# A change to a kernel

A Trainium2 kernel in raw Bass. Each change is traced through the code before it is run; then its result is given, and at the end why.

## The kernel

This version passes the check below. Parts that the changes do not touch are left out, as marked.

~~~python
import concourse.bass as bass
from concourse import mybir
from contextlib import ExitStack
F32 = mybir.dt.float32
F32R = mybir.dt.float32r
BF16 = mybir.dt.bfloat16
U8 = mybir.dt.uint8
ALU = mybir.AluOpType
ACT = mybir.ActivationFunctionType
AX = mybir.AxisListType.X
P = 128
B, T, D = 8, 64, 256
NT = B * T
TT = NT // P
DC = D // P
# ... lines 16 to 20 left out
def bc(ap, axis, n):
    v = ap.unsqueeze(axis)
    shape = list(v.shape)
    shape[axis] = n
    return v.broadcast_to(shape)
# ... lines 26 to 35 left out
    def step(ins, wait=True):
# ... lines 37 to 42 left out
    def __init__(self, nc, ctx):
        self.nc, self.ctx, self.sems = nc, ctx, []
        self.x = self.sb("resid", [P, TT, D])
        self.xn = self.sb("xn", [P, TT, D])
        self.xnT = self.sb("xnT", [P, DC, NT])
        self.ident = self.sb("ident", [P, P])
        self.stats = self.sb("stats", [P, TT, 6])
        self.meanvar = self.sb("meanvar", [P, TT, 2])
        self.vareps = self.sb("vareps", [P, TT])
        self.std = self.sb("std", [P, TT])
        self.rstd = self.sb("rstd", [P, TT])
        self.newton = self.sb("newton", [P, TT])
        self.psum = ctx.enter_context(nc.psum_tensor("ps", [P, 4096], F32))
        self.ps = [self.psum[:, 1024 * i:1024 * i + 1024] for i in range(4)]
    def sb(self, name, shape, dt=F32, ctx=None):
        return (ctx or self.ctx).enter_context(self.nc.sbuf_tensor(name, shape, dt))
    def sem(self, name):
        s = self.nc.alloc_semaphore(name=name)
        self.sems.append(s)
        return s
    def retire_sems(self):
        old, self.sems = self.sems, []
        return old
    def warm(self, bank, count):
        for _ in range(count):
# ... lines 68 to 71 left out
    def __init__(self, core, tag):
        self.c = core
        self.var = core.sem(tag + "_ln_var")
        self.std = core.sem(tag + "_ln_std")
        self.xn = core.sem(tag + "_xn_ready")
        self.xnT_psum = core.sem(tag + "_xnT_psum")
        self.xnT = core.sem(tag + "_xnT_ready")
    def vector_stats(self, step, src, first=0):
# ... lines 80 to 84 left out
    def vector_norm(self, eng, step, src, dst, eps, ready, first=0):
# ... lines 86 to 99 left out
    def vector(self, eng, step, first=0):
# ... lines 101 to 135 left out
        last = nc.tensor.matmul(out, a[i], b[j], start=start and n == 0, stop=stop and n == 2,
                                skip_group_check=skip)
    return last
def xattn0(core, x_d, ctxT_d, maskT_d, wqT_d, wkvT_d, woT_d, nbias_d):
    nc = core.nc
    H, HD = 16, 16
    HC = P // HD
    RT, HR = 4, 2
    NU, NP = 4, 4
# ... lines 145 to 148 left out
        sb = lambda name, shape, dt=F32: core.sb("a_" + name, shape, dt, ctx)
        sem = lambda name: core.sem("a_" + name)
        wq = sb("wq", [P, DC, D])
# ... lines 152 to 174 left out
        x_in, wk_in, wv_in, w_in, const = sem("x_in"), sem("wk_in"), sem("wv_in"), sem("w_in"), sem("const")
# ... lines 176 to 185 left out
        o_ready, y_psum, x_out = sem("o_ready"), sem("y_psum"), sem("x_out")
        split_count = lambda b, c: 2 * DC + DC * (b - 1) + c + 1
        norm = Norm(core, "a")
        ident, x = core.ident, core.x
# ... lines 190 to 192 left out
        block = ctx.enter_context(nc.Block())
# ... lines 194 to 542 left out
def memory0(core, a):
# ... lines 544 to 548 left out
    with ExitStack() as ctx:
        sb = lambda name, shape, dt=F32: core.sb("b_" + name, shape, dt, ctx)
        sem = lambda name: core.sem("b_" + name)
        wB, wC, wout = sb("wB", [P, DC, D]), sb("wC", [P, DC, D]), sb("wout", [P, DC, D])
        wdt1, wdt2, bdt1 = sb("wdt1", [P, DC, RANK]), sb("wdt2", [RANK + 1, D]), sb("bdt1", [RANK, 1])
        rows = sb("rows", [P, 3, D])
# ... lines 555 to 566 left out
        base = sb("base", [P, TT, D])
        dt_in, e_in, b_in, c_in, o_in = sem("dt_in"), sem("e_in"), sem("b_in"), sem("c_in"), sem("o_in")
        rows_in, omega_ready = sem("rows_in"), sem("omega_ready")
        const, rows_ready, pool_step, dve_step = sem("const"), sem("rows_ready"), sem("pool_step"), sem("dve_step")
# ... lines 571 to 577 left out
        y_psum, base_ready, x_out = sem("y_psum"), sem("base_ready"), sem("x_out")
        norm = Norm(core, "b")
        x, xn, xnT = core.x, core.xn, core.xnT
        part = lambda v, h: v[:, 2 * h:2 * h + 2, :]
        sums = lambda i, h: core.bank(i + h).rearrange("p (j d) -> p j d", d=D)
        block = ctx.enter_context(nc.Block())
        @block.sync
        def _(sp):
            for dst, src in ((skip, "D"), (omega, "omega_base")):
                sp.dma_start(dst[:], a["L0_attn_" + src].partition_broadcast(P)).then_inc(e_in, 16)
            sp.dma_start(wdt1[:], a["L0_attn_W_dt1"].rearrange("(c p) o -> p c o", p=P)).then_inc(dt_in, 16)
            sp.dma_start(wdt2[0:RANK, :], a["L0_attn_W_dt2"]).then_inc(dt_in, 16)
            sp.dma_start(wdt2[RANK:RANK + 1, :], a["L0_attn_b_dt2"].partition_broadcast(1)).then_inc(dt_in, 16)
            sp.dma_start(bdt1[:], a["L0_attn_b_dt1"]).then_inc(dt_in, 16)
            for i, src in enumerate(("B", "C", "out")):
                sp.dma_start(rows[:, i, :], a["L0_attn_b_" + src].partition_broadcast(P)).then_inc(rows_in, 16)
            for w, src, done in ((wB, "B", b_in), (wC, "C", c_in), (wout, "out", o_in)):
                sp.dma_start(w[:], a["L0_attn_W_" + src].rearrange("(c p) o -> p c o", p=P)).then_inc(done, 16)
# ... lines 596 to 773 left out
class Gate:
    def __init__(self, core, ctx, tag, top, scale):
        self.c, self.top, self.scale, self.tag = core, top, scale, tag
        sb = lambda name, shape: core.sb(tag + name, shape, F32, ctx)
        self.rw, self.rb = sb("_gate_w", [P, DC, E]), sb("_gate_b", [P, E])
        self.tri = sb("_gate_tri", [P, E, E])
        self.mx, self.sm = sb("_gate_max", [P, TT]), sb("_gate_sum", [P, TT])
        self.p, self.w = sb("_gate_p", [P, TT, E]), sb("_gate_wt", [P, TT, E])
        self.gt, self.eq = sb("_gate_gt", [P, TT, E, E]), sb("_gate_eq", [P, TT, E, E])
        self.rank = sb("_gate_rank", [P, TT, E])
        self.wT = sb("_gate_wT", [E, NT])
        sem = lambda name: core.sem(tag + "_gate_" + name)
        self.inn, self.const = sem("in"), sem("const")
        self.logits, self.shifted, self.exp = sem("logits"), sem("shifted"), sem("exp")
        self.weights, self.wT_psum, self.wT_ready = sem("weights"), sem("wT_psum"), sem("wT_ready")
    def sync(self, sp, w, b):
        sp.dma_start(self.rw[:], w.rearrange("(c p) e -> p c e", p=P)).then_inc(self.inn, 16)
        sp.dma_start(self.rb[:], b.partition_broadcast(P)).then_inc(self.inn, 16)
    def gpsimd(self, step):
        g = self.c.nc.gpsimd
        step(g.memset(self.tri[:], 1.0))
        g.affine_select(out=self.tri[:], in_=self.tri[:], compare_op=ALU.is_gt, fill=0.0, base=0,
                        pattern=[[1, E], [-1, E]], channel_multiplier=0).then_inc(self.const, 1)
    def vector(self, dve, step):
        V = self.c.nc.vector
# ... lines 799 to 818 left out
        last = V.scalar_tensor_tensor(w[:], self.rank[:], float(self.top), p[:], ALU.is_lt, ALU.mult)
# ... lines 820 to 829 left out
        A = self.c.nc.scalar
# ... lines 831 to 840 left out
class Experts:
    LAG, RH, RG = 2, 4, 4
    def __init__(self, core, ctx, tag, gate, hidden, func, in_ready, in_count):
        self.c, self.tag, self.gate, self.func = core, tag, gate, func
        self.F, self.NF = hidden, hidden // P
        self.in_ready, self.in_count = in_ready, in_count
        sb = lambda name, shape, dt=F32: core.sb(tag + name, shape, dt, ctx)
        NF, HF = self.NF, self.NF // 2
        self.HF = HF
        self.w1 = [sb(f"_w1_{i}", [P, DC, HF * P]) for i in range(2)]
# ... lines 851 to 853 left out
        self.b1, self.b2 = sb("_b1", [P, E, NF]), sb("_b2", [E, D])
# ... lines 855 to 857 left out
        sem = lambda name: core.sem(tag + "_" + name)
# ... lines 859 to 870 left out
    def load(self, sp, e, i, w1_d, w2_d):
        rows = self.HF * P
# ... lines 873 to 887 left out
    def sync(self, sp, w1_d, w2_d):
        with sp.Fori(1, E) as e:
            for i in (0, 2, 1, 3):
                sp.wait_ge(self.hi[i], e)
                sp.wait_ge(self.lo[i], e)
                self.load(sp, e, i, w1_d, w2_d)
# ... lines 894 to 900 left out
    def gpsimd(self, pool):
        def body(e):
            self.low(pool, e, 0)
            self.low(pool, e, 2)
            self.low(pool, e, 1)
            self.low(pool, e, 3)
        with pool.Fori(1, E) as e:
            body(e)
    def wait_slot(self, engine, sem, e, f, ring):
        wait_if_positive(engine, sem, self.NF * e + f + 1 - ring)
    def high(self, act, e, i):
        raw, (hi, _) = self.parts()[i]
        NF, HF = self.NF, self.HF
# ... lines 914 to 920 left out
    def scalar(self, act, inT):
        A, NF = self.c.nc.scalar, self.NF
# ... lines 923 to 945 left out
        V, x = self.c.nc.vector, self.c.x
# ... lines 947 to 982 left out
    def tensor(self, pe):
        t, NF, HF = self.c.nc.tensor, self.NF, self.HF
        def first(e, f):
# ... lines 986 to 1032 left out
class Mixture:
    def __init__(self, core, ctx, tag, top, hidden, func, scale, in_ready, weights):
        self.c, self.tag = core, tag
        self.rw, self.rb, self.w1, self.b1, self.w2, self.b2 = weights
        self.gate = Gate(core, ctx, tag, top, scale)
        self.experts = Experts(core, ctx, tag, self.gate, hidden, func, in_ready, DC)
        self.pool_step, self.dve_step = core.sem(tag + "_pool_step"), core.sem(tag + "_dve_step")
# ... lines 1040 to 1050 left out
            def _(sp):
                self.experts.sync(sp, self.w1, self.w2)
            @block.gpsimd
            def _(pool):
                self.c.nc.clear_and_free_semaphores(finished)
                self.experts.gpsimd(pool)
            @block.scalar
            def _(act):
                if norm:
                    norm.scalar(act)
                self.experts.scalar(act, inT)
            @block.vector
            def _(dve):
                step = stepper(dve, self.dve_step)
                if norm:
                    norm.vector(dve, step)
                self.experts.vector(dve, step, inT)
            @block.tensor
            def _(pe):
                if norm:
                    norm.tensor(pe)
                self.gate.tensor_logits(pe, inT)
                self.experts.tensor(pe)
                self.c.warm(0, 5)
def ffn0(core, a):
    nc = core.nc
    finished = core.retire_sems()
    H, HD = 16, 8
    HP = H // 2
    ROWS = 32
    HR = ROWS // HD
    NR = P // ROWS
    with ExitStack() as ctx:
        sem = lambda name: core.sem("c_" + name)
        mlaT = core.sb("c_mlaT", [P, DC, NT], F32, ctx)
        mlaT_ready = sem("mlaT_ready")
        mixture = Mixture(core, ctx, "d", 2, 4 * P, ACT.Gelu, 0.3, mlaT_ready,
                          [a["L0_ffn_" + n] for n in ("router_w", "router_b", "w1", "b1", "w2", "b2")])
        norm = Norm(core, "c")
        x, xn, xnT = core.x, core.xn, core.xnT
        with ExitStack() as inner:
            sb = lambda name, shape, dt=F32: core.sb("c_" + name, shape, dt, inner)
            wq, wk, wv = (sb(n, [P, DC, P]) for n in ("wq", "wk", "wv"))
# ... lines 1094 to 1104 left out
            const, pool_step, dve_step = sem("const"), sem("pool_step"), sem("dve_step")
# ... lines 1106 to 1117 left out
            def _(sp):
                for dst, src, done in ((wk, a["L0_ffn_k_w"], k_in), (wq, a["L0_ffn_q_w"], q_in),
                                       (wv, a["L0_ffn_v_w"], v_in)):
                    sp.dma_start(dst[:], src.rearrange("(c p) o -> p c o", p=P)).then_inc(done, 16)
                for dst, src, done in ((bk, "k_b", k_in), (bq, "q_b", q_in), (bv, "v_b", o_in), (bo, "o_b", o_in)):
                    sp.dma_start(dst[:], a["L0_ffn_" + src]).then_inc(done, 16)
                sp.dma_start(wo[:], a["L0_ffn_o_w"][0:P, :]).then_inc(o_in, 16)
                mixture.prepare_sync(sp)
            @block.gpsimd
            def _(pool):
# ... lines 1128 to 1130 left out
                step(g.affine_select(out=headmask[:], in_=headmask[:], compare_op=ALU.is_ge, fill=0.0,
                                     base=0, pattern=[[-HD, H]], channel_multiplier=1))
                step(g.affine_select(out=headmask[:], in_=headmask[:], compare_op=ALU.is_ge, fill=0.0,
                                     base=HD - 1, pattern=[[HD, H]], channel_multiplier=-1))
# ... lines 1135 to 1228 left out
            def _(pe):
# ... lines 1230 to 1241 left out
                def scores(j):
# ... lines 1243 to 1245 left out
                    for second, tiles in enumerate((((0, 0), (0, 2), (1, 1), (1, 3)), ((0, 1), (0, 3), (1, 0), (1, 2)))):
                        if second == 1:
                            pe.wait_ge(s_first, NR * (j + 1))
                        for g, r in tiles:
                            b, rows = 2 * j + g, slice(ROWS * r, ROWS * r + ROWS)
# ... lines 1251 to 1279 left out
                def turn(j):
# ... lines 1281 to 1283 left out
                    t.transpose(core.bank(7)[:, j * P:(j + 1) * P], ao[:, j, :, :].rearrange("p h d -> p (h d)"),
                                core.ident[:]).then_inc(oT_psum, 1)
# ... lines 1286 to 1294 left out
                project(2, wk).then_inc(k_psum, 1)
                pe.wait_ge(q_in, 32)
                project(3, wq).then_inc(q_psum, 1)
# ... lines 1298 to 1317 left out
                output(0)
# ... lines 1319 to 1325 stand in the diff
    NG = HP // 2
    x, xn, xnT = core.x, core.xn, core.xnT
    with ExitStack() as ctx:
        qc = core.sb("e_qc", [P, DC, B, H * T], F32, ctx)
# ... lines 1330 to 1342 left out
        norm = Norm(core, "e")
# ... lines 1344 to 1353 left out
        def act_queries(b, half):
            cols = slice(HALF * P * half, HALF * P * (half + 1))
            nc.scalar.copy(qb[0][:, :, cols], queries_of(b, half)).then_inc(qb_hi, 1)
# ... lines 1357 to 1393 left out
            last.then_inc(s_psum, 1)
# ... lines 1395 to 1401 stand in the diff
            q_psum, q_hi, q_lo = sem("q_psum"), sem("q_hi"), sem("q_lo")
# ... lines 1403 to 1405 left out
            EARLY = 22
            @block.sync
            def _(sp):
                sp.dma_start(wq[:], a["L1_xattn_w_q"].rearrange("(c p) o -> p c o", p=P)).then_inc(wq_in, 16)
                sp.dma_start(wk[:], a["L1_xattn_w_k"].rearrange("(p r) d -> r p d", r=P)).then_inc(wk_in, 16)
                load_features(sp, 0)
                load_keys(sp, 0)
            @block.gpsimd
            def _(pool):
                nc.clear_and_free_semaphores(finished)
                for i in range(2):
                    pool.wait_ge(wk_hi, i + 1)
                    ps = slice(HALF * i, HALF * (i + 1))
                    nc.gpsimd.tensor_tensor(wk2[1][:, ps, :], wk[:, ps, :], wk2[0][:, ps, :].bitcast(F32),
                                            ALU.subtract).then_inc(wk_lo, 1)
                pool_features(pool, 0)
# ... lines 1422 to 1425 left out
            def _(act):
                def high(p):
                    act.wait_ge(q_psum, p + 1)
                    nc.scalar.copy(q2[0][:, p, :], core.bank(2 + p % 2)).then_inc(q_hi, 1)
# ... lines 1430 to 1452 left out
            def _(dve):
                norm.vector(dve, stepper(dve, dve_step), TT)
                for p in range(HP):
                    dve.wait_ge(q_hi, p + 1)
                    nc.vector.tensor_tensor(q2[1][:, p, :], core.bank(2 + p % 2), q2[0][:, p, :].bitcast(F32),
                                            ALU.subtract).then_inc(q_lo, 1)
                for half in range(2):
                    for u in range(H * half + 1, H * (half + 1), 2):
                        dve.wait_ge(c_psum, u + 1)
                        nc.vector.tensor_scalar(into(u), core.bank(4 + u % NB).rearrange("p (b q) -> p b q", b=B),
                                                HD ** -0.5, None, ALU.mult).then_inc(c_dve, 1)
                        if u == EARLY + 1:
                            dve_maximum(dve, 0, 0)
                        if u == EARLY + 7:
                            dve_divide(dve, 0, 0)
                    dve.wait_ge(c_dve, HP * (half + 1))
                    dve_queries(dve, 0, half)
            @block.tensor
            def _(pe):
                def unit(u):
# ... lines 1473 to 1476 left out
                    rows = slice(HD * (h % 2), HD * (h % 2) + HD)
# ... lines 1478 to 1496 left out
        with ExitStack() as inner:
# ... lines 1498 to 1508 left out
            y_psum, x_out, x_stats = sem("y_psum"), sem("x_out"), sem("x_stats")
            block = inner.enter_context(nc.Block())
            @block.sync
            def _(sp):
                for b in range(1, B):
                    sp.wait_ge(t_hi, 2 * b)
                    sp.wait_ge(t_lo, 4 * b)
                    load_features(sp, b)
                    sp.wait_ge(n_hi, 2 * b)
                    sp.wait_ge(n_lo, 4 * b)
# ... lines 1519 to 1526 stand in the diff
                        pool.wait_ge(n_hi, 2 * b + i // 2 + 1)
                        nc.gpsimd.tensor_tensor(cN[1][:, ks, :], raw[:, ks, :], cN[0][:, ks, :].bitcast(F32),
                                                ALU.subtract).then_inc(n_lo, 1)
                keys(0)
                with pool.Fori(1, B) as b:
                    pool_features(pool, b)
                    keys(b)
                pool.wait_ge(wo_hi, 1)
                nc.gpsimd.tensor_tensor(wo2[1], wo[:], wo2[0].bitcast(F32), ALU.subtract).then_inc(wo_lo, 1)
            @block.scalar
            def _(act):
                def context_features(b):
                    act.wait_ge(t_in, 16 * b + 16)
                    wait_if_positive(act, s_psum, HP * b)
                    for c in range(DC):
                        nc.scalar.copy(cT[0][:, c, :], rawT[:, c, :]).then_inc(t_hi, 1)
                def context_keys(b):
                    act.wait_ge(n_in, 16 * b + 16)
                    wait_if_positive(act, o_psum, HP * b)
                    for i in range(2):
                        ks = slice(KT // 2 * i, KT // 2 * (i + 1))
                        nc.scalar.copy(cN[0][:, ks, :], raw[:, ks, :]).then_inc(n_hi, 1)
# ... lines 1549 to 1732 left out
def attn1(core, a, mixture):
    nc = core.nc
    H, HD = 8, 64
    HC = H * HD // P
    EPS = 1e-6
    Y_BANKS = (0, 1, 6, 7)
    x, xn, xnT = core.x, core.xn, core.xnT
    with ExitStack() as ctx:
        sb = lambda name, shape, dt=F32: core.sb("h_" + name, shape, dt, ctx)
        sem = lambda name: core.sem("h_" + name)
        wq, wk, wv = (sb(n, [P, DC, H * HD]) for n in ("wq", "wk", "wv"))
# ... lines 1744 to 1756 left out
        w_in, const, pool_step, dve_step = sem("w_in"), sem("const"), sem("pool_step"), sem("dve_step")
# ... lines 1758 to 1766 left out
        y_psum, x_out, rest_ready, x_stats = sem("y_psum"), sem("x_out"), sem("rest_ready"), sem("x_stats")
        last_ready = sem("last_ready")
        norm, norm2 = Norm(core, "h"), Norm(core, "i")
        Y = lambda j: core.bank(Y_BANKS[j])[:, 0:D]
        block = ctx.enter_context(nc.Block())
        @block.sync
        def _(sp):
            def load(dst, src, sem):
                sp.dma_start(dst[:], a["L1_attn_" + src].rearrange("(c p) o -> p c o", p=P)).then_inc(sem, 16)
            load(wq, "Wq", q_in)
            for dst, src in ((bq, "bq"), (bk, "bk"), (bv, "bv"), (alpha, "alpha"), (aug, "aug_param")):
                sp.dma_start(dst[:], a["L1_attn_" + src]).then_inc(w_in, 16)
            load(wk, "Wk", k_in)
            load(wv, "Wv", v_in)
            load(wo, "Wo", o_in)
            for dst, src in ((bo, "bo"), (lns, "ln_scale"), (lnb, "ln_bias")):
                sp.dma_start(dst[:], a["L1_attn_" + src].partition_broadcast(P)).then_inc(end_in, 16)
            mixture.prepare_sync(sp)
# ... lines 1785 to 1889 left out
        def _(pe):
# ... lines 1891 to 1936 left out
            for c in range(HC):
# ... lines 1938 to 1941 left out
                for j in range(TT):
                    last = t.matmul(Y(j), prod[:, c, j * P:(j + 1) * P], wo[:, c, :], start=False, stop=c == HC - 1,
                                    skip_group_check=True)
# ... lines 1945 to 1956 stand in the diff
        self.EXTRA = (NT - 1) // self.BS
        self.NB = E + self.EXTRA
# ... lines 1959 to 1969 stand in the diff
        self.tri, self.one = sb("_tri", [P, P], BF16), sb("_one", [P, P], BF16)
        self.eye, self.ones = sb("_eye", [P, P], BF16), sb("_ones", [P, P])
# ... lines 1972 to 1978 stand in the diff
        one = slice(e, e + 1) if isinstance(e, int) else bass.ds(e, 1)
        i = k % self.RING
        sp.dma_start(self.w1[i][:], self.w1_d[one, :, :].rearrange("o (c p) f -> (o p) c f", p=P)
                     ).then_inc(self.w1_in[i], 16)
    def load_w2(self, sp, k, e):
        one = slice(e, e + 1) if isinstance(e, int) else bass.ds(e, 1)
        i = k % self.RING
        sp.dma_start(self.w2[i][:], self.w2_d[one, :, :].rearrange("o (f p) d -> (o p) f d", p=P)
                     ).then_inc(self.w2_in[i], 16)
    def load_b1(self, sp, k, e):
        one = slice(e, e + 1) if isinstance(e, int) else bass.ds(e, 1)
        p, first = k // 2, self.BS * (k % 2)
# ... lines 1991 to 1998 left out
        sp.dma_start(self.b1[i][first:first + self.BS, :],
# ... lines 2000 to 2003 left out
    def prepare_sync(self, sp):
# ... lines 2005 to 2011 stand in the diff
    CONSTANTS = 10
    def prepare_gpsimd(self, pool):
# ... lines 2014 to 2020 stand in the diff
        g.iota(self.steps[:], [[self.BS, self.EXTRA]], base=self.BS, channel_multiplier=0, **exact).then_inc(self.const, 1)
        g.iota(self.index[:], [[1, self.EXTRA]], base=0, channel_multiplier=0, **exact).then_inc(self.const, 1)
# ... lines 2023 to 2025 left out
        g.affine_select(out=self.tri[:], in_=self.tri[:], compare_op=ALU.is_gt, fill=0.0, base=0,
                        pattern=[[1, P]], channel_multiplier=-1).then_inc(self.const, 1)
        step(g.memset(self.eye[:], 0.0))
        g.affine_select(out=self.eye[:], in_=self.eye[:], compare_op=ALU.not_equal, fill=1.0, base=0,
                        pattern=[[-1, P]], channel_multiplier=1).then_inc(self.const, 1)
        last = self.NP - 1
        pool.wait_ge(self.const, self.CONSTANTS - 1)
        g.iota(self.rows[self.BS:P, last:last + 1], [[0, 1]], base=P * last, channel_multiplier=1,
               **exact).then_inc(self.const, 1)
    def run(self):
        core, nc, norm, tag = self.c, self.c.nc, self.norm, self.tag
        x, xn, xnT = core.x, core.xn, core.xnT
        NP, NG, NF, RING, EXTRA, BS = self.NP, self.NG, self.NF, self.RING, self.EXTRA, self.BS
# ... lines 2039 to 2042 left out
        with ExitStack() as ctx:
            sb = lambda name, shape, dt=F32: core.sb(tag + name, shape, dt, ctx)
            sem = lambda name: core.sem(tag + "_" + name)
# ... lines 2046 to 2050 left out
            xs = [sb("_x_" + n, [P, TT, D], F32R) for n in ("hi", "lo")]
            lg, ex = sb("_lg", [P, TT, E]), sb("_ex", [P, TT, E])
            mx, sm, top = sb("_mx", [P, TT]), sb("_sm", [P, TT]), sb("_top", [P, TT])
            cand, best = sb("_cand", [P, TT, E]), sb("_best", [P, TT])
            mine = sb("_mine", [P, TT, E], BF16)
            mineT = sb("_mineT", [E, NT])
            more, extra = sb("_more", [P, E, EXTRA]), sb("_extra", [P, E])
            last_x, first_x, jump = sb("_last_x", [P, E]), sb("_first_x", [P, E]), sb("_jump", [P, E])
            over, place = sb("_over", [P, TT, E]), sb("_place", [P, TT])
# ... lines 2060 to 2072 stand in the diff
            counts, mineT_psum, mineT_ready = sem("counts"), sem("mineT_psum"), sem("mineT_ready")
            expert_ready, diag_ready = sem("expert_ready"), sem("diag_ready")
            row_psum, row_ready = sem("row_psum"), sem("row_ready")
            perm_ready, permT_ready = sem("perm_ready"), sem("permT_ready")
# ... lines 2077 to 2083 stand in the diff
            acc = lambda j: core.bank(5 + j // 2)[:, D * (j % 2):D * (j % 2) + D]
            block = ctx.enter_context(nc.Block())
            @block.sync
            def _(sp):
                def reload(p, experts):
                    sp.wait_ge(h_psum, 2 * (p - RP + 1))
                    for k, e in zip(self.blocks(p), experts):
                        self.load_w1(sp, k, e)
# ... lines 2092 to 2097 left out
                sp.dma_start(self.b2[:], self.b2_d).then_inc(self.b_in, 16)
                for k in range(self.EARLY - 2, RING):
# ... lines 2100 to 2102 left out
                    if k >= self.EARLY:
# ... lines 2104 to 2106 left out
                for p in range(E // 2, NP):
                    reload(p, chosen[2 * p - E:2 * p - E + 2])
                rows = self.out_d.rearrange("(j p) d -> p j d", p=P)
                for i in range(2):
# ... lines 2111 to 2116 stand in the diff
                norm.scalar(act)
                act.wait_ge(norm.xn, TT)
                A.copy(xs[0][:], xn[:]).then_inc(xs_hi, 1)
# ... lines 2120 to 2122 left out
                A.copy(mineT[:], y_bank[0:E, :]).then_inc(mineT_ready, 1)
                act.wait_ge(row_psum, 1)
                A.copy(slotrow[:], route_bank).then_inc(row_ready, 1)
                def turned(n):
                    act.wait_ge(hT_psum, n + 1)
                    if n >= 2:
                        act.wait_ge(y_psum, n - 1)
# ... lines 2130 to 2137 stand in the diff
                        act.wait_ge(h_biased, n + 1)
# ... lines 2139 to 2143 left out
                high(NP - 1)
            @block.vector
            def _(dve):
# ... lines 2147 to 2150 left out
                V.tensor_tensor(xs[1][:], xn[:], xs[0][:].bitcast(F32), ALU.subtract).then_inc(xs_lo, 1)
# ... lines 2152 to 2157 left out
                V.tensor_tensor(lg[:], lg[:], bc(mx[:], 2, E), ALU.subtract).then_inc(shifted, 1)
# ... lines 2159 to 2161 left out
                V.tensor_tensor(mine[:], bc(self.order[:], 1, TT), bc(best[:], 2, E),
                                ALU.is_equal).then_inc(mine_ready, 1)
# ... lines 2164 to 2169 left out
                step(V.scalar_tensor_tensor(jump[:], first_x[:], float(BS), self.first[:], ALU.mult, ALU.add))
                step(V.scalar_tensor_tensor(over[:], rank, float(BS), bc(jump[:], 1, TT), ALU.is_ge, ALU.mult))
                step(V.tensor_tensor(over[:], over[:], rank, ALU.add))
                dve.wait_ge(mine_ready, 1)
                step(V.tensor_tensor(over[:], over[:], mine[:], ALU.mult))
# ... lines 2175 to 2197 stand in the diff
                step(V.tensor_tensor(before[:], bc(last_x[:], 1, EXTRA), bc(self.index[:], 2, E), ALU.is_le))
# ... lines 2199 to 2202 left out
                step(V.reduce_max(top[:], ex[:], AX))
# ... lines 2204 to 2212 stand in the diff
                    if i == 0:
# ... lines 2214 to 2216 left out
                    V.tensor_tensor(h[n % 2][:], h_bank(n), self.b1[p % RP][:, 4 * P * i:4 * P * i + 4 * P], ALU.add
                                    ).then_inc(h_biased, 1)
                def low(p):
                    dve.wait_ge(y_hi, p + 1)
                    V.tensor_tensor(y[p % 2][1][:], y_bank[:, 0:D], y[p % 2][0][:].bitcast(F32), ALU.subtract
                                    ).then_inc(y_lo, 1)
# ... lines 2223 to 2238 stand in the diff
            @block.tensor
            def _(pe):
# ... lines 2241 to 2258 left out
                for j in range(TT):
# ... lines 2260 to 2275 stand in the diff
                    if i == 0:
                        pe.wait_ge(xg_ready, p // 2 + 1)
                        for k in self.blocks(p):
                            pe.wait_ge(self.w1_in[k % RING], 16 * (k // RING) + 16)
                    if n >= 2:
                        pe.wait_ge(h_biased, n - 1)
                    for c in range(DC):
                        for side in range(2):
                            k, part = (2 * p, side) if alone(p) else (2 * p + side, i)
                            first, at = P * (p % 2) + BS * (k % 2), BS * side
# ... lines 2286 to 2289 left out
                def turn(n):
# ... lines 2291 to 2295 left out
                    for f in range(4):
                        last = t.transpose(hT_bank(n)[:, P * f:P * f + P], h[n % 2][:, f * P:(f + 1) * P], core.ident[:])
                    last.then_inc(hT_psum, 1)
                def output(n):
                    p, i = n // 2, n % 2
                    pe.wait_ge(hT_ready, n + 1)
# ... lines 2302 to 2309 stand in the diff
                            at = BS * side
                            last = t.matmul(y_bank[at:at + BS, 0:D], hT[n % 2][:, f, at:at + BS],
                                            self.w2[k % RING][:, 4 * part + f, :], start=i == 0 and f == 0,
# ... lines 2313 to 2328 stand in the diff
                last.then_inc(row_psum, 1)
                def bias():
                    pe.wait_ge(mineT_ready, 1)
                    pe.wait_ge(self.b_in, 16)
                    for j in range(TT):
                        t.matmul(acc(j), mineT[:, j * P:(j + 1) * P], self.b2[:], start=False, stop=False,
                                 skip_group_check=True)
                for p in range(NP):
# ... lines 2337 to 2360 stand in the diff
    with ExitStack() as ctx:
        core = Core(nc, ctx)
        xattn0(core, a["x"], a["ctxT"], a["maskT"], a["L0_xattn_Wq"], a["L0_xattn_Wkv"], a["L0_xattn_Wo"],
# ... lines 2364 to 2371 stand in the diff
    ctx, mask = a.pop("ctx_1024"), a.pop("mask_BxSxS2_bk0")
    a["x"] = a["x"].reshape(NT, D)
# ... lines 2374 to 2397 left out
~~~

## The check

Each version is built for the chip and then run in the instruction-level simulator with its race detector on. The run must end, and the outputs must be finite and agree with the reference within bounds. A version can fail by a data race, a semaphore race, a deadlock, NaN or inf, wrong values, a read of memory that it has not written, or a refusal by the build. The simulator fills memory that was never written with NaN and refuses most reads of bytes that still belong to an earlier tile.

## Change 1, to the kernel above

~~~diff
--- before.py
+++ after.py
@@ -1319,7 +1319,7 @@
                 turn(TT - 1)
                 output(1)
         mixture.run(mlaT, None, finished)
-def xattn1(core, a, finished):
+def xattn1(core, a, finished, early):
     nc = core.nc
     H, HD = 16, 64
     HP = H // 2
@@ -1395,7 +1395,7 @@
         with ExitStack() as inner:
             sb = lambda name, shape, dt=F32: core.sb("e_" + name, shape, dt, inner)
             sem = lambda name: core.sem("e_" + name)
-            wq, wk = sb("wq", [P, DC, H * HD]), sb("wk", [P, HP, D])
+            wq, wk = early.w1, sb("wk", [P, HP, D])
             wk2 = [sb("wk_" + n, [P, HP, D], F32R) for n in ("hi", "lo")]
             q2 = [sb("q_" + n, [P, HP, NT], F32R) for n in ("hi", "lo")]
             wq_in, wk_in, wk_hi, wk_lo = sem("wq_in"), sem("wk_in"), sem("wk_hi"), sem("wk_lo")
@@ -1519,8 +1519,10 @@
                     load_keys(sp, b)
                 sp.dma_start(wv[:], a["L1_xattn_w_v"].rearrange("(c p) o -> p c o", p=P)).then_inc(v_in, 16)
                 sp.dma_start(wo[:], a["L1_xattn_w_o"].rearrange("(h p) o -> p h o", p=P)).then_inc(v_in, 16)
+                early.sync(sp)
             @block.gpsimd
             def _(pool):
+                early.gpsimd()
                 def keys(b):
                     for i in range(4):
                         ks = slice(KT // 4 * i, KT // 4 * (i + 1))
@@ -1945,12 +1947,34 @@
                     if c == HC - 1:
                         last.then_inc(y_psum, 1)
             core.warm(2, 19)
+class Ahead:
+    SLOTS = 8 * P
+    DIRECT = 2
+    def __init__(self, core, tag, w1_d):
+        self.c, self.w1_d = core, w1_d
+        self.w1 = core.sb(tag + "_w1_0", [P, DC, 8 * P])
+        self.zero = core.sb(tag + "_zero", [P, D])
+        self.y_rows = core.nc.dram_tensor(tag + "_y_rows", (self.SLOTS, D), F32).ap()
+        self.x_rows = core.nc.dram_tensor(tag + "_x_rows", (self.SLOTS, D), F32).ap()
+        sem = lambda name: core.sem(tag + "_" + name)
+        self.w1_in, self.zeroed, self.zero_out = sem("w1_0_in"), sem("zeroed"), sem("zero_out")
+    def gpsimd(self):
+        self.c.nc.gpsimd.memset(self.zero[:], 0.0).then_inc(self.zeroed, 1)
+    def sync(self, sp):
+        sp.dma_start(self.w1[:], self.w1_d[0, :, :].rearrange("(c p) f -> p c f", p=P)).then_inc(self.w1_in, 16)
+        sp.wait_ge(self.zeroed, 1)
+        first = self.SLOTS - self.DIRECT * P
+        sp.dma_start(self.y_rows[first:, :].rearrange("(i p) d -> p i d", p=P),
+                     bc(self.zero[:], 1, self.DIRECT)).then_inc(self.zero_out, 16)
+        sp.dma_start(self.x_rows[2 * P:, :].rearrange("(i p) d -> p i d", p=P),
+                     bc(self.zero[:], 1, self.SLOTS // P - 2)).then_inc(self.zero_out, 16)
+    ZEROS = 32
 class Routed:
     RING = 8
     EARLY = 6
     BS = 64
-    def __init__(self, core, ctx, tag, weights, norm, out_d):
-        self.c, self.tag, self.norm, self.out_d = core, tag, norm, out_d
+    def __init__(self, core, ctx, tag, weights, norm, out_d, early):
+        self.c, self.tag, self.norm, self.out_d, self.early = core, tag, norm, out_d, early
         self.rw_d, self.rb_d, self.w1_d, self.b1_d, self.w2_d, self.b2_d = weights
         self.F = 8 * P
         self.NF = self.F // P
@@ -1959,11 +1983,11 @@
         self.NP = (self.NB + 1) // 2
         self.NG = (self.NP + 1) // 2
         sb = lambda name, shape, dt=F32: core.sb(tag + name, shape, dt, ctx)
-        self.w1 = [sb(f"_w1_{i}", [P, DC, self.F]) for i in range(self.EARLY)]
+        self.w1 = [early.w1] + [sb(f"_w1_{i}", [P, DC, self.F]) for i in range(1, self.EARLY)]
         self.w2 = [sb(f"_w2_{i}", [P, self.NF, D]) for i in range(self.EARLY)]
         self.b1 = [sb(f"_b1_{i}", [P, self.F]) for i in range(self.EARLY // 2 - 1)]
         self.rw, self.rb = sb("_gate_w", [P, DC, E]), sb("_gate_b", [P, E])
-        self.slots = sb("_slots", [P, 2 * P * self.NG])
+        self.slots = sb("_slots", [P, 2 * P])
         self.rows = sb("_rows", [P, self.NP])
         self.order, self.first = sb("_order", [P, E]), sb("_first", [P, E])
         self.steps, self.index = sb("_steps", [P, self.EXTRA]), sb("_index", [P, self.EXTRA])
@@ -1972,7 +1996,7 @@
         sem = lambda name: core.sem(tag + "_" + name)
         self.gate_in, self.b_in, self.const = sem("gate_in"), sem("b_in"), sem("const")
         self.pool_step = sem("pool_step")
-        self.w1_in = [sem(f"w1_{i}_in") for i in range(self.RING)]
+        self.w1_in = [early.w1_in] + [sem(f"w1_{i}_in") for i in range(1, self.RING)]
         self.w2_in = [sem(f"w2_{i}_in") for i in range(self.RING)]
         self.b1_in = [sem(f"b1_{i}_in") for i in range(self.RING // 2)]
     def load_w1(self, sp, k, e):
@@ -2005,7 +2029,8 @@
         sp.dma_start(self.rw[:], self.rw_d.rearrange("(c p) e -> p c e", p=P)).then_inc(self.gate_in, 16)
         sp.dma_start(self.rb[:], self.rb_d.partition_broadcast(P)).then_inc(self.gate_in, 16)
         for k in range(self.EARLY):
-            self.load_w1(sp, k, k)
+            if k > 0:
+                self.load_w1(sp, k, k)
             if k < self.EARLY - 2:
                 self.load_b1(sp, k, k)
             self.load_w2(sp, k, k)
@@ -2014,7 +2039,7 @@
         g = self.c.nc.gpsimd
         step = stepper(pool, self.pool_step)
         exact = dict(allow_small_or_imprecise_dtypes=True)
-        g.iota(self.slots[:], [[1, 2 * P * self.NG]], base=0, channel_multiplier=0, **exact).then_inc(self.const, 1)
+        g.iota(self.slots[:], [[1, 2 * P]], base=0, channel_multiplier=0, **exact).then_inc(self.const, 1)
         step(g.iota(self.rows[:], [[P, self.NP]], base=0, channel_multiplier=1, **exact))
         g.iota(self.order[:], [[1, E]], base=-E, channel_multiplier=0, **exact).then_inc(self.const, 1)
         g.iota(self.first[:], [[-self.BS, E]], base=(E - 1) * self.BS, channel_multiplier=0, **exact).then_inc(self.const, 1)
@@ -2060,13 +2085,19 @@
             slot = sb("_slot", [P, TT])
             before, owner = sb("_before", [P, EXTRA, E]), sb("_owner", [P, EXTRA])
             expert = sb("_expert", [P, EXTRA], mybir.dt.int32)
-            perm = [sb(f"_perm{i}", [P, TT, 2 * P], F32R) for i in range(2)]
+            perm = sb("_perm", [P, TT, 2 * P], F32R)
             permT = [sb(f"_permT{i}", [P, NT], F32R) for i in range(2)]
             diag, slotrow = sb("_diag", [P, TT, P]), sb("_slotrow", [P, NT])
             xg = [sb(f"_xg{i}", [P, DC, 2 * P]) for i in range(2)]
             h = [sb(f"_h{i}", [P, 4 * P]) for i in range(2)]
             hT = [sb(f"_hT{i}", [P, 4, P]) for i in range(2)]
             y = [[sb(f"_y{i}_{n}", [P, D], F32R) for n in ("hi", "lo")] for i in range(2)]
+            whole = [xnT[:, i, 0:D] for i in range(2)]
+            back, place32 = xn, sb("_place32", [P, TT], mybir.dt.uint32)
+            early, VIA = self.early, NP - self.early.DIRECT
+            place_ready, y_out, y_back = sem("place_ready"), [sem("y_out_even"), sem("y_out_odd")], sem("y_back")
+            xr = [xnT[:, :, D:NT]] + [sb(f"_xr{i}", [P, 2, D])[:] for i in range(1, NG - 1)]
+            x_put, x_in = sem("x_put"), [sem(f"x_in_{i}") for i in range(NG - 1)]
             dve_step = sem("dve_step")
             xs_hi, xs_lo = sem("xs_hi"), sem("xs_lo")
             logits, shifted, exped, mine_ready = sem("logits"), sem("shifted"), sem("exped"), sem("mine_ready")
@@ -2077,7 +2108,7 @@
             g_psum, xg_ready, h_psum, h_biased = sem("g_psum"), sem("xg_ready"), sem("h_psum"), sem("h_biased")
             h_ready, hT_psum, hT_ready, y_psum = sem("h_ready"), sem("hT_psum"), sem("hT_ready"), sem("y_psum")
             y_hi, y_lo, placed = sem("y_hi"), sem("y_lo"), sem("placed")
-            x_out, stored = sem("x_out"), sem("stored")
+            x_out, stored, x_via = sem("x_out"), sem("stored"), sem("x_via")
             gather_bank, y_bank, route_bank = core.bank(0), core.bank(1), core.bank(7)
             h_bank = lambda n: core.bank(2 + n % 2)
             hT_bank = lambda n: core.bank(4 if n % 2 == 0 else 7)
@@ -2111,6 +2142,28 @@
                     sp.wait_ge(x_out, 2 * i + 2)
                     sp.dma_start(rows[:, 2 * i:2 * i + 2, :], x[:, 2 * i:2 * i + 2, :]).then_inc(stored, 16)
                 sp.wait_ge(stored, 32)
+            @block.gpsimd
+            def _(pool):
+                g = nc.gpsimd
+                rows = lambda j: bass.IndirectOffsetOnAxis(ap=place32[:, j:j + 1], axis=0)
+                pool.wait_ge(place_ready, 1)
+                pool.wait_ge(early.zero_out, early.ZEROS)
+                pool.wait_ge(norm.xn, TT)
+                for j in range(TT):
+                    g.indirect_dma_start(early.x_rows, rows(j), xn[:, j, :], None).then_inc(x_put, 16)
+                pool.wait_ge(x_put, 16 * TT)
+                pool.wait_ge(g_psum, 1)
+                for i in range(NG - 1):
+                    g.dma_start(xr[i], early.x_rows[2 * P * (i + 1):2 * P * (i + 2), :].rearrange("(i p) d -> p i d", p=P)
+                                ).then_inc(x_in[i], 16)
+                for p in range(VIA):
+                    pool.wait_ge(y_hi, p + 1)
+                    g.dma_start(early.y_rows[P * p:P * p + P, :], whole[p % 2]).then_inc(y_out[p % 2], 16)
+                for i in range(2):
+                    pool.wait_ge(y_out[i], 16 * VIA // 2)
+                pool.wait_ge(xs_lo, 1)
+                for j in range(TT):
+                    g.indirect_dma_start(back[:, j, :], None, early.y_rows, rows(j)).then_inc(y_back, 16)
             @block.scalar
             def _(act):
                 A = nc.scalar
@@ -2130,8 +2183,13 @@
                     A.copy(hT[n % 2][:], hT_bank(n).rearrange("p (f n) -> p f n", f=4)).then_inc(hT_ready, 1)
                 def high(p):
                     act.wait_ge(y_psum, min(2 * p + 2, NCH))
-                    if p >= 2:
-                        act.wait_ge(placed, p - 1)
+                    if p < VIA:
+                        if p >= 2:
+                            act.wait_ge(y_out[p % 2], 16 * (p // 2))
+                        A.copy(whole[p % 2], y_bank[:, 0:D]).then_inc(y_hi, 1)
+                        return
+                    if p >= VIA + 2:
+                        act.wait_ge(placed, p - VIA - 1)
                     A.copy(y[p % 2][0][:], y_bank[:, 0:D]).then_inc(y_hi, 1)
                 for p in range(NP):
                     for n in steps(p):
@@ -2175,23 +2233,20 @@
                 step(V.reduce_sum(place[:], over[:], AX))
                 step(V.tensor_scalar(best[:], best[:], float(BS), float(E * BS), ALU.mult, ALU.add))
                 step(V.tensor_tensor(slot[:], best[:], place[:], ALU.add))
-                def gather_map(g):
-                    if g >= 2:
-                        dve.wait_ge(g_psum, g - 1)
-                    for j in range(TT):
-                        V.tensor_scalar(perm[g % 2][:, j, :], self.slots[:, 2 * P * g:2 * P * g + 2 * P],
-                                        slot[:, j:j + 1], None, ALU.is_equal).then_inc(perm_ready, 1)
+                V.tensor_copy(place32[:], slot[:]).then_inc(place_ready, 1)
                 def gathered(g):
                     dve.wait_ge(g_psum, g + 1)
                     if g >= 2:
                         dve.wait_ge(h_psum, 4 * (g - 1))
                     V.tensor_copy(xg[g % 2][:], gather_bank.rearrange("p (c n) -> p c n", c=DC)).then_inc(xg_ready, 1)
                 def scatter_map(k):
-                    if k >= 2:
-                        dve.wait_ge(placed, k - 1)
+                    if k >= VIA + 2:
+                        dve.wait_ge(placed, k - VIA - 1)
                     V.tensor_scalar(permT[k % 2][:], slotrow[:], self.rows[:, k:k + 1], None,
                                     ALU.is_equal).then_inc(permT_ready, 1)
-                gather_map(0)
+                for j in range(TT):
+                    V.tensor_scalar(perm[:, j, :], self.slots[:], slot[:, j:j + 1], None,
+                                    ALU.is_equal).then_inc(perm_ready, 1)
                 for j in range(TT):
                     V.tensor_scalar(diag[:, j, :], core.ident[:], slot[:, j:j + 1], None,
                                     ALU.mult).then_inc(diag_ready, 1)
@@ -2204,9 +2259,9 @@
                 step(V.reciprocal(sm[:], sm[:]))
                 step(V.tensor_tensor(top[:], top[:], sm[:], ALU.mult))
                 gathered(0)
-                gather_map(1)
                 dve.wait_ge(row_ready, 1)
-                scatter_map(0)
+                for k in range(VIA, NP):
+                    scatter_map(k)
                 def biased(n):
                     p, i = n // 2, n % 2
                     dve.wait_ge(h_psum, n + 1)
@@ -2223,16 +2278,17 @@
                 for p in range(NP):
                     for n in steps(p):
                         biased(n)
-                    if p >= 1:
+                    if p > VIA:
                         low(p - 1)
                     if p % 2 == 0 and p // 2 + 1 < NG:
                         gathered(p // 2 + 1)
-                    if p % 2 == 0 and p // 2 + 2 < NG:
-                        gather_map(p // 2 + 2)
-                    if p >= 1:
-                        scatter_map(p)
+                dve.wait_ge(y_back, 16 * TT)
+                for j in range(TT):
+                    V.scalar_tensor_tensor(x[:, j, :], back[:, j, :], top[:, j:j + 1], x[:, j, :], ALU.mult,
+                                           ALU.add).then_inc(x_via, 1)
                 low(NP - 1)
-                dve.wait_ge(placed, NP)
+                dve.wait_ge(x_via, TT)
+                dve.wait_ge(placed, NP - VIA)
                 for j in range(TT):
                     V.scalar_tensor_tensor(x[:, j, :], acc(j), top[:, j:j + 1], x[:, j, :], ALU.mult,
                                            ALU.add).then_inc(x_out, 1)
@@ -2260,16 +2316,22 @@
                     last = t.matmul(y_bank[0:E, j * P:(j + 1) * P], mine[:, j, :], self.eye[:], start=True, stop=True)
                 last.then_inc(mineT_psum, 1)
                 core.warm(2, 9)
-                def gather(g):
-                    pe.wait_ge(perm_ready, TT * (g + 1))
-                    if g >= 1:
-                        pe.wait_ge(xg_ready, g)
+                def gather():
+                    pe.wait_ge(perm_ready, TT)
                     for c in range(DC):
                         for j in range(TT):
                             for i in range(2):
                                 last = t.matmul(gather_bank[:, 2 * P * c:2 * P * c + 2 * P],
-                                                xs[i][:, j, c * P:(c + 1) * P], perm[g % 2][:, j, :],
+                                                xs[i][:, j, c * P:(c + 1) * P], perm[:, j, :],
                                                 start=j == 0 and i == 0, stop=j == TT - 1 and i == 1)
+                    last.then_inc(g_psum, 1)
+                def gather_rows(g):
+                    pe.wait_ge(x_in[g - 1], 16)
+                    pe.wait_ge(xg_ready, g)
+                    for c in range(DC):
+                        for i in range(2):
+                            last = t.transpose(gather_bank[:, 2 * P * c + P * i:2 * P * c + P * i + P],
+                                               xr[g - 1][:, i, c * P:(c + 1) * P], core.ident[:])
                     last.then_inc(g_psum, 1)
                 def hidden(n):
                     p, i = n // 2, n % 2
@@ -2302,8 +2364,10 @@
                     if i == 0:
                         for k in self.blocks(p):
                             pe.wait_ge(self.w2_in[k % RING], 16 * (k // RING) + 16)
-                        if p >= 1:
-                            pe.wait_ge(y_lo, p)
+                        if 1 <= p <= VIA:
+                            pe.wait_ge(y_hi, p)
+                        if p > VIA:
+                            pe.wait_ge(y_lo, p - VIA)
                     for f in range(4):
                         for side in range(2):
                             k, part = (2 * p, side) if alone(p) else (2 * p + side, i)
@@ -2313,16 +2377,16 @@
                                             stop=(i == 1 or alone(p)) and f == 3)
                     last.then_inc(y_psum, 1)
                 def scatter(k):
-                    pe.wait_ge(permT_ready, k + 1)
-                    pe.wait_ge(y_lo, k + 1)
+                    pe.wait_ge(permT_ready, k - VIA + 1)
+                    pe.wait_ge(y_lo, k - VIA + 1)
                     for j in range(TT):
                         for i in range(2):
                             last = t.matmul(acc(j), permT[k % 2][:, j * P:(j + 1) * P], y[k % 2][i][:],
-                                            start=k == 0 and i == 0 and j % 2 == 0, stop=k == NP - 1 and i == 1,
+                                            start=k == VIA and i == 0 and j % 2 == 0, stop=k == NP - 1 and i == 1,
                                             skip_group_check=True)
                     last.then_inc(placed, 1)
                 pe.wait_ge(xs_lo, 1)
-                gather(0)
+                gather()
                 pe.wait_ge(diag_ready, TT)
                 for j in range(TT):
                     last = t.matmul(route_bank[:, j * P:(j + 1) * P], self.ones[:], diag[:, j, :], start=True, stop=True)
@@ -2337,24 +2401,25 @@
                     for n in steps(p):
                         hidden(n)
                     if p == 0:
-                        gather(1)
+                        gather_rows(1)
                     else:
                         for n in steps(p - 1):
                             output(n)
                     for n in steps(p):
                         turn(n)
-                    if p >= 1:
+                    if p > VIA:
                         scatter(p - 1)
                     if p >= 2 and p % 2 == 0 and p // 2 + 1 < NG:
-                        gather(p // 2 + 1)
+                        gather_rows(p // 2 + 1)
                 for n in steps(NP - 1):
                     output(n)
                 bias()
                 scatter(NP - 1)
-def attn1_ffn1(core, a, out):
+def attn1_ffn1(core, a, out, early):
     with ExitStack() as ctx:
         norm = Norm(core, "j")
-        mixture = Routed(core, ctx, "k", [a["L1_ffn_" + n] for n in ("Wg", "bg", "W1", "b1", "W2", "b2")], norm, out)
+        mixture = Routed(core, ctx, "k", [a["L1_ffn_" + n] for n in ("Wg", "bg", "W1", "b1", "W2", "b2")], norm, out,
+                         early)
         attn1(core, a, mixture)
         mixture.run()
 def program(nc, a, out):
@@ -2364,8 +2429,10 @@
                a["L0_xattn_nbias"])
         memory0(core, a)
         ffn0(core, a)
-        xattn1(core, a, core.retire_sems())
-        attn1_ffn1(core, a, out)
+        finished = core.retire_sems()
+        early = Ahead(core, "k", a["L1_ffn_W1"])
+        xattn1(core, a, finished, early)
+        attn1_ffn1(core, a, out, early)
 def layout(inputs):
     import numpy as np
     a = {k: np.asarray(v) for k, v in inputs.items()}
~~~

### Trace

1. Hunks in order.
- `xattn1` gains `early`, and `wq` becomes `early.w1`.
- Second xattn1 block: `early.sync(sp)` last on SP, `early.gpsimd()` first on Pool.
- New `Ahead`: `w1`, `zero`, DRAM `y_rows` and `x_rows`, semaphores `w1_in`, `zeroed`, `zero_out`.
- `Routed`: `w1[0]` and `w1_in[0]` shared, `slots` cut to 2P columns, load of k=0 skipped.
- `run`: one `perm`; `whole` and `xr[0]` in `xnT`; `back` is `xn`; `place32`, two more `xr`, new semaphores.
- New Pool program: scatter xn, load `xr`, store y, gather y.
- ACT `high`, the DVE scatter maps and final sum, and PE `output`, `scatter` renumbered around VIA; PE `gather_rows` is new.
- `program` passes `early`.

2. Constants. EXTRA = 511//64 = 7. E is not printed. SLOTS = 1024 fits E = 8: NB = 15, NP = 8, NG = 4, VIA = 6. The last pair has a single block, whose two halves are summed by the duplicated `rows[self.BS:P, last]` entries. Pairs 6 and 7 stay on the matmul scatter, so that trick survives.

3. `wq` as `early.w1`: [P, 2, 1024] F32 both ways. Could the W1 load overtake reads of `wq`? The load is issued in the second `nc.Block()`, after the block that uses `wq` has ended, and behind SP's loop over b=1..7. The order rests on the block boundary.

4. Semaphore life. `finished = core.retire_sems()` runs before `Ahead` is built, so the clear in xattn1 does not touch `w1_in`, `zeroed` or `zero_out`. No later retire is printed. `w1_in[0]` gets 16 from Ahead and 16 for k=8; PE waits for 16*(k//8)+16 = 16, then 32. These agree with the skipped load.

5. Zeros. Pool memsets `zero` and increments `zeroed`; SP waits for 1. `y_rows[768:]` is 256 rows, i=2, source [P,2,D]. `x_rows[256:]` is 768 rows, i=6, source count 8-2 = 6. The two increments make 32 = ZEROS. A repeated source in a DMA is legal per the Trainium skill's DMA page.

6. Space in Routed, bytes per partition. Saved: one perm 4*256*4 = 4096, and slots (1024-256)*4 = 3072. Added: zero 1024, place32 16, xr 2*2048 = 4096. Net -2032. First xattn1 phase: +1024. Second: +9216, while the first phase's wk 8K, wk2 16K and q2 32K are gone; the second phase's own buffers are left out, so that total cannot be formed.

7. place32. `slot` comes from a `step`, then `V.tensor_copy(place32[:], slot[:])` increments `place_ready`. Slot = expert*64 + place, an exact small integer within 0..959. Pool waits for it.

8. Row scatter. Pool waits `zero_out` 32 and `norm.xn` 4, then issues four indirect writes from `xn[:, j, :]`. Are indices repeated? Each token has its own slot; the one-hot gather map of the passing kernel already needs this. The four DMAs are mutually unordered but hit different rows; only a detector treating the whole destination as written would object. `x_put` is waited at its full 64 before any read of `x_rows`.

9. Loading `xr`. i=0..2 read rows 256-511, 512-767 and 768-1023. Each was zeroed or written. `xr[0]` lies in `xnT[:, :, 256:512]`. Are the logits still reading xnT? Pool waits `g_psum` 1, raised by a PE matmul after the logits, and matmuls complete in program order. `xr[1]` and `xr[2]` are fresh. Each has its own `x_in`.

10. `gather_rows(g)`, g=1,2,3. It waits x_in[g-1] 16 and xg_ready g, so DVE has emptied bank 0. Output columns 256c+128i+0..127 hold features c*128.. by slots i*128+p, matching the `(c n)` view. All F32, so transpose dtypes agree. DVE's `gathered(g)` waits g_psum g+1; for g=2 it waits h_psum 4, which covers pairs 0 and 1 on xg[0]; for g=3 it waits 8.

11. First turns. PE does hidden(0), hidden(1), gather_rows(1); Pool's load needs only place_ready, zeros, xn, x_put 64 and g_psum 1, all earlier. DVE: gathered(0), both scatter maps, biased(0), biased(1), gathered(1). hidden(4) needs xg_ready 2, given at DVE p=0. No cycle.

12. `whole`. ACT p=0 and 1 write xnT[:, 0/1, 0:256], disjoint from `xr[0]`, after y_psum, which follows the logits. p=2 waits y_out[0] 16, p=3 y_out[1] 16, p=4 and 5 wait 32. Can two DMAs share a parity semaphore in flight? The DMA for p=2 is issued only after y_hi 3, which follows ACT's wait for p=0's full count, so they cannot.

13. Bank 1 reuse. output of pair p=1..6 waits y_hi p, ACT's only read of p-1. Pair 7 waits y_lo 1, DVE low(6), which itself waits y_hi 7. Both readers are then covered.

14. Direct pairs. scatter_map(6) and (7) fill permT[0] and [1]; k >= 8 never occurs. At p=7 DVE runs low(6), and PE runs scatter(6) with permT_ready 1 and y_lo 1. After output(14) and `bias()`, scatter(7) waits 2 and 2. high(6) and high(7) use y[0] and y[1] once each, so the removed `placed` waits are not needed.

15. Accumulator. start is true at k=6 for j=0 and 2. It clears banks 5 and 6; j=1 and 3 then overwrite where bits are clear. The bias comes after scatter(6) and adds. `placed` reaches 2 = NP-VIA.

16. Return path. Pool waits y_out 16*6//2 = 48 on both, three DMAs each. The overwrite of `xn` follows xs_lo 1 (DVE read, itself after ACT's xs_hi), x_put 64 (scatter reads) and g_psum 1 (PE transposes). Rows 0-767 come from y, 768-1023 from zeros, so every gathered row is finite.

17. Tail. DVE waits y_back 64, adds back*top into x, runs low(7), waits x_via 4 and placed 2, then adds acc*top. Does anything upstream need DVE after the y_back wait? Pool needs only y_hi 6, and PE's output(14) needs y_lo 1, already given. No deadlock. Each token gets expert output once: via slots have no match in rows of pairs 6 and 7, and direct slots read zero.

18. Constants on Pool: the `slots` iota still increments once, so CONSTANTS = 10 holds. `perm` is written once and PE waits perm_ready 4.

19. Weighing. No printed line fails. The riskiest new access is the reuse of `xnT` and `xn` by DMA while the routing readers exist; `pool.wait_ge(g_psum, 1)` and `pool.wait_ge(xs_lo, 1)` close it. What remains is the unseen space of the second xattn1 phase and the detector's view of four unordered indirect writes. The forecast is a pass.

Verdict before the run: it passes the check (chance of passing: 80 in 100).

### Result

The version passed the check.

## Why change 1 passed

A near version failed with a semaphore race:

~~~text
SemaphoreRace: Activation (I-8014) waits for semaphore $149 k_y_out >= 16, which can be met by Pool (I-7937) (incremented it to 16) and also by Pool (I-7939) (incremented it to 32): on hardware the wait may pass after either.
~~~

From that version to this one:

~~~diff
--- before.py
+++ after.py
@@ -2096,5 +2096,5 @@
             back, place32 = xn, sb("_place32", [P, TT], mybir.dt.uint32)
             early, VIA = self.early, NP - self.early.DIRECT
-            place_ready, y_out, y_back = sem("place_ready"), sem("y_out"), sem("y_back")
+            place_ready, y_out, y_back = sem("place_ready"), [sem("y_out_even"), sem("y_out_odd")], sem("y_back")
             xr = [xnT[:, :, D:NT]] + [sb(f"_xr{i}", [P, 2, D])[:] for i in range(1, NG - 1)]
             x_put, x_in = sem("x_put"), [sem(f"x_in_{i}") for i in range(NG - 1)]
@@ -2159,6 +2159,7 @@
                 for p in range(VIA):
                     pool.wait_ge(y_hi, p + 1)
-                    g.dma_start(early.y_rows[P * p:P * p + P, :], whole[p % 2]).then_inc(y_out, 16)
-                pool.wait_ge(y_out, 16 * VIA)
+                    g.dma_start(early.y_rows[P * p:P * p + P, :], whole[p % 2]).then_inc(y_out[p % 2], 16)
+                for i in range(2):
+                    pool.wait_ge(y_out[i], 16 * VIA // 2)
                 pool.wait_ge(xs_lo, 1)
                 for j in range(TT):
@@ -2185,5 +2186,5 @@
                     if p < VIA:
                         if p >= 2:
-                            act.wait_ge(y_out, 16 * (p - 1))
+                            act.wait_ge(y_out[p % 2], 16 * (p // 2))
                         A.copy(whole[p % 2], y_bank[:, 0:D]).then_inc(y_hi, 1)
                         return
~~~

The tightest new place is the return path of the expert outputs. ACT fills `whole[p % 2]`, and Pool sends it out with `g.dma_start(early.y_rows[P * p:P * p + P, :], whole[p % 2])`. ACT copies pairs 0 and 1 without waiting for any store, so both stores can be in flight together. Before pair 2 overwrites `whole[0]`, it must know that store 0 has finished.

The near version counted every store on one `y_out` and waited with `act.wait_ge(y_out, 16 * (p - 1))`, which is 16 at p=2. The message says that this wait can be met by Pool I-7937 or by I-7939. These are likely stores 0 and 1; the message does not name the pairs.

The passing version increments `y_out[p % 2]` and waits for `16 * (p // 2)`. That is 16 on the even semaphore at p=2, 16 on the odd one at p=3, and 32 at p=4 and 5. Store 2 is issued after `y_hi` 3, which follows ACT's wait for store 0, so one parity never has two stores in flight.

The rule is in the Trainium skill's DMA page: two DMAs in flight on one semaphore can satisfy a wait before the earlier one has landed, so each in-flight slot needs its own semaphore. The message applies it here. Chip behaviour of either version is not run.

The trace in hindsight. The forecast was right. Step 12 decided it: it asked whether two stores can share a parity semaphore in flight and closed this with `y_hi` 3 following ACT's wait, the very point on which the near version failed. Step 16 recounted the final waits as 48 on each parity, three stores each. 

Step 2 inferred E = 8 from `SLOTS`. Step 3 rested on a block boundary, step 6 could not total the second phase, and step 9 took the order of the logits from left-out lines. For this checker, the result settles the open doubts about space and about the four unordered indirect writes of step 8.

To carry over. When a change sends alternating buffers out by DMA and reuses them on a partial semaphore count, check which stores can be in flight at each wait; give each buffer its own semaphore, and confirm that its next store is issued only after the previous one's full count has been waited for.
